# Earlier second projection in the attention start-up, and a routing-table build shared between the Scalar and Vector engines

A Trainium2 kernel in raw Bass, reviewed for correctness before it was run.

## The reference

~~~python
import numpy as np
import jax
import jax.numpy as jnp
def _softmax(x, axis=-1):
    return jax.nn.softmax(x, axis=axis)
def _gelu(x):
    return jax.nn.gelu(x, approximate=True)
def _silu(x):
    return jax.nn.silu(x)
def _sigmoid(x):
    return jax.nn.sigmoid(x)
def _layernorm(x, axis=-1, eps=1e-05):
    m = jnp.mean(x, axis=axis, keepdims=True)
    v = jnp.var(x, axis=axis, keepdims=True)
    return (x - m) / jnp.sqrt(v + eps)
def _scatter_add(tgt, idx, src, axis=0):
    return tgt.at[idx].add(src)
def _segment_sum(src, seg, n):
    return jax.ops.segment_sum(src, seg, n)
kernel_name = 'mk_hybrid_d1_jaxref_r4_891d67'
def setup_inputs(seed: int=0):
    np.random.seed(seed)
    _w = jnp.asarray
    def _L0_attn_a_setup():
        import jax, jax.numpy as jnp
        import numpy as np
        from math import log2, floor
        HEADS = 16
        DIM_HEAD = 64
        SCALE = DIM_HEAD ** (-0.5)
        def _get_slopes(heads):
            def pow2_slopes(n):
                start = 2 ** (-2 ** (-(log2(n) - 3)))
                return [start * start ** i for i in range(n)]
            if log2(heads).is_integer():
                return pow2_slopes(heads)
            c = 2 ** floor(log2(heads))
            return pow2_slopes(c) + pow2_slopes(2 * c)[0::2][:heads - c]
        key = jax.random.key(seed)
        k1, k2, k3 = jax.random.split(key, 3)
        b, n, dim = (2, 512, 256)
        inner = HEADS * DIM_HEAD
        x = jax.random.normal(k1, (b, n, dim), dtype=jnp.float32)
        w_qkv = jax.random.normal(k2, (dim, 3 * inner), dtype=jnp.float32) * dim ** (-0.5)
        w_out = jax.random.normal(k3, (inner, dim), dtype=jnp.float32) * inner ** (-0.5)
        b_out = jnp.zeros((dim,), dtype=jnp.float32)
        return {'x': x, 'w_qkv': w_qkv, 'w_out': w_out, 'b_out': b_out}
    _L0_attn_a_in = _L0_attn_a_setup()
    def _L0_attn_b_setup():
        import jax, jax.numpy as jnp
        import numpy as np
        INF_APPROX = 1e+30
        ROTARY_BASE = 10000.0
        D_HEAD = 128
        def _rope(x, base=ROTARY_BASE):
            _, length, _, width = x.shape
            half = width // 2
            positions = jnp.arange(length, dtype=x.dtype)
            dims = jnp.arange(half, dtype=x.dtype)
            ang_freqs = jnp.power(base, -dims / half)
            radians = positions[:, None] * ang_freqs[None, :]
            cos = jnp.cos(radians)[None, :, None, :]
            sin = jnp.sin(radians)[None, :, None, :]
            even, odd = jnp.split(x, 2, axis=-1)
            return jnp.concatenate([even * cos - odd * sin, even * sin + odd * cos], axis=-1)
        key = jax.random.key(seed)
        k1, k2, k3, k4, k5 = jax.random.split(key, 5)
        B, T, M, H, D = (2, 1024, 256, 8, 128)
        n_layer = 24
        x = jax.random.normal(k1, (B, T, M), dtype=jnp.float32)
        std_qkv = M ** (-0.5)
        std_o = (M * 2 * n_layer) ** (-0.5)
        w_aq = jnp.zeros((M, H, D), dtype=jnp.float32)
        w_ak = std_qkv * jax.random.normal(k3, (M, H, D), dtype=jnp.float32)
        w_av = std_qkv * jax.random.normal(k4, (M, H, D), dtype=jnp.float32)
        w_ao = std_o * jax.random.normal(k5, (H, D, M), dtype=jnp.float32)
        return {'x': x, 'w_aq': w_aq, 'w_ak': w_ak, 'w_av': w_av, 'w_ao': w_ao}
    _L0_attn_b_in = _L0_attn_b_setup()
    def _L0_ffn_setup():
        import jax, jax.numpy as jnp
        import numpy as np
        B, S, D = (2, 256, 256)
        E, K, I = (8, 2, 256)
        LIMIT = 7.0
        ALPHA = 1.702
        def _swiglu(t, limit):
            glu = jnp.minimum(t[..., ::2], limit)
            lin = jnp.clip(t[..., 1::2], -limit, limit)
            return glu * jax.nn.sigmoid(ALPHA * glu) * (lin + 1.0)
        key = jax.random.key(seed)
        k0, k1, k2, k3 = jax.random.split(key, 4)
        return {'x': jax.random.normal(k0, (B, S, D), jnp.float32), 'norm_w': jnp.ones((D,), jnp.float32), 'gate_w': jax.random.normal(k1, (E, D), jnp.float32) / np.sqrt(D).astype(np.float32), 'gate_b': jnp.zeros((E,), jnp.float32), 'mlp1_w': jax.random.normal(k2, (E, 2 * I, D), jnp.float32) / np.sqrt(D).astype(np.float32), 'mlp1_b': jnp.zeros((E, 2 * I), jnp.float32), 'mlp2_w': jax.random.normal(k3, (E, D, I), jnp.float32) / np.sqrt(I).astype(np.float32), 'mlp2_b': jnp.zeros((E, D), jnp.float32)}
    _L0_ffn_in = _L0_ffn_setup()
    _d = {'L0_attn_a_x': _L0_attn_a_in['x'], 'L0_attn_a_w_qkv': _L0_attn_a_in['w_qkv'], 'L0_attn_a_w_out': _L0_attn_a_in['w_out'], 'L0_attn_a_b_out': _L0_attn_a_in['b_out'], 'L0_attn_b_w_aq': _L0_attn_b_in['w_aq'], 'L0_attn_b_w_ak': _L0_attn_b_in['w_ak'], 'L0_attn_b_w_av': _L0_attn_b_in['w_av'], 'L0_attn_b_w_ao': _L0_attn_b_in['w_ao'], 'L0_ffn_norm_w': _L0_ffn_in['norm_w'], 'L0_ffn_gate_w': _L0_ffn_in['gate_w'], 'L0_ffn_gate_b': _L0_ffn_in['gate_b'], 'L0_ffn_mlp1_w': _L0_ffn_in['mlp1_w'], 'L0_ffn_mlp1_b': _L0_ffn_in['mlp1_b'], 'L0_ffn_mlp2_w': _L0_ffn_in['mlp2_w'], 'L0_ffn_mlp2_b': _L0_ffn_in['mlp2_b']}
    _x0 = _d['L0_attn_a_x']
    _d['L0_attn_a_x'] = jax.random.normal(jax.random.fold_in(jax.random.key(seed), 1), (8, 512, 256), dtype=_x0.dtype)
    del _x0
    return _d
def reference(L0_attn_a_x, L0_attn_a_w_qkv, L0_attn_a_w_out, L0_attn_a_b_out, L0_attn_b_w_aq, L0_attn_b_w_ak, L0_attn_b_w_av, L0_attn_b_w_ao, L0_ffn_norm_w, L0_ffn_gate_w, L0_ffn_gate_b, L0_ffn_mlp1_w, L0_ffn_mlp1_b, L0_ffn_mlp2_w, L0_ffn_mlp2_b):
    def _L0_attn_a_ref(x, w_qkv, w_out, b_out):
        import jax, jax.numpy as jnp
        import numpy as np
        from math import log2, floor
        HEADS = 16
        DIM_HEAD = 64
        SCALE = DIM_HEAD ** (-0.5)
        def _get_slopes(heads):
            def pow2_slopes(n):
                start = 2 ** (-2 ** (-(log2(n) - 3)))
                return [start * start ** i for i in range(n)]
            if log2(heads).is_integer():
                return pow2_slopes(heads)
            c = 2 ** floor(log2(heads))
            return pow2_slopes(c) + pow2_slopes(2 * c)[0::2][:heads - c]
        b, n, _ = x.shape
        qkv = x @ w_qkv
        q, k, v = jnp.split(qkv, 3, axis=-1)
        def to_heads(t):
            return t.reshape(b, n, HEADS, DIM_HEAD).transpose(0, 2, 1, 3)
        q, k, v = map(to_heads, (q, k, v))
        q = q * SCALE
        sim = jnp.einsum('bhid,bhjd->bhij', q, k)
        slopes = jnp.asarray(_get_slopes(HEADS), dtype=sim.dtype)[:, None, None]
        i = jnp.arange(n)
        rel = -jnp.abs(i[None, :] - i[:, None]).astype(sim.dtype)
        sim = sim + rel[None, :, :] * slopes
        causal = jnp.triu(jnp.ones((n, n), dtype=bool), 1)
        mask_value = -jnp.finfo(sim.dtype).max
        sim = jnp.where(causal, mask_value, sim)
        attn = jax.nn.softmax(sim, axis=-1)
        out = jnp.einsum('bhij,bhjd->bhid', attn, v)
        out = out.transpose(0, 2, 1, 3).reshape(b, n, HEADS * DIM_HEAD)
        return out @ w_out + b_out
    def _L0_attn_b_ref(x, w_aq, w_ak, w_av, w_ao):
        import jax, jax.numpy as jnp
        import numpy as np
        INF_APPROX = 1e+30
        ROTARY_BASE = 10000.0
        D_HEAD = 128
        def _rope(x, base=ROTARY_BASE):
            _, length, _, width = x.shape
            half = width // 2
            positions = jnp.arange(length, dtype=x.dtype)
            dims = jnp.arange(half, dtype=x.dtype)
            ang_freqs = jnp.power(base, -dims / half)
            radians = positions[:, None] * ang_freqs[None, :]
            cos = jnp.cos(radians)[None, :, None, :]
            sin = jnp.sin(radians)[None, :, None, :]
            even, odd = jnp.split(x, 2, axis=-1)
            return jnp.concatenate([even * cos - odd * sin, even * sin + odd * cos], axis=-1)
        B, T, M = x.shape
        q = jnp.einsum('btm,mhd->bthd', x, w_aq)
        k = jnp.einsum('btm,mhd->bthd', x, w_ak)
        v = jnp.einsum('btm,mhd->bthd', x, w_av)
        q = _rope(q)
        k = _rope(k)
        s = jnp.einsum('bihd,bjhd->bhij', q, k) / D_HEAD
        i = jnp.arange(T)[:, None]
        j = jnp.arange(T)[None, :]
        mask = (i < j).astype(x.dtype)[None, None, :, :]
        s = s - jnp.asarray(INF_APPROX, x.dtype) * mask
        p = jax.nn.softmax(s, axis=-1)
        o = jnp.einsum('bhij,bjhd->bihd', p, v)
        r = jnp.einsum('bihd,hdm->bim', o, w_ao)
        return r
    def _L0_ffn_ref(x, norm_w, gate_w, gate_b, mlp1_w, mlp1_b, mlp2_w, mlp2_b):
        import jax, jax.numpy as jnp
        import numpy as np
        B, S, D = (2, 256, 256)
        E, K, I = (8, 2, 256)
        LIMIT = 7.0
        ALPHA = 1.702
        def _swiglu(t, limit):
            glu = jnp.minimum(t[..., ::2], limit)
            lin = jnp.clip(t[..., 1::2], -limit, limit)
            return glu * jax.nn.sigmoid(ALPHA * glu) * (lin + 1.0)
        eps = jnp.finfo(x.dtype).eps
        h = x * jax.lax.rsqrt(jnp.mean(x * x, axis=-1, keepdims=True) + eps) * norm_w
        flat = h.reshape(-1, D)
        logits = flat @ gate_w.T + gate_b
        vals, idx = jax.lax.top_k(logits, K)
        wts = jax.nn.softmax(vals, axis=-1)
        t1 = jnp.einsum('td,efd->tef', flat, mlp1_w) + mlp1_b
        act = _swiglu(t1, LIMIT)
        y = jnp.einsum('tei,edi->ted', act, mlp2_w) + mlp2_b
        sel = jnp.take_along_axis(y, idx[:, :, None], axis=1)
        out = jnp.sum(sel * wts[:, :, None], axis=1).reshape(x.shape)
        return x + out
    x = L0_attn_a_x
    x = x + _L0_attn_a_ref(_layernorm(x, axis=-1), L0_attn_a_w_qkv, L0_attn_a_w_out, L0_attn_a_b_out)
    x = x + _L0_ffn_ref(_layernorm(x, axis=-1), L0_ffn_norm_w, L0_ffn_gate_w, L0_ffn_gate_b, L0_ffn_mlp1_w, L0_ffn_mlp1_b, L0_ffn_mlp2_w, L0_ffn_mlp2_b)
    x = x + _L0_attn_b_ref(_layernorm(x, axis=-1), L0_attn_b_w_aq, L0_attn_b_w_ak, L0_attn_b_w_av, L0_attn_b_w_ao)
    x = x + _L0_ffn_ref(_layernorm(x, axis=-1), L0_ffn_norm_w, L0_ffn_gate_w, L0_ffn_gate_b, L0_ffn_mlp1_w, L0_ffn_mlp1_b, L0_ffn_mlp2_w, L0_ffn_mlp2_b)
    return x
_drawn_inputs = setup_inputs
def setup_inputs(seed=0):
    import zlib
    import numpy as np
    out = dict(_drawn_inputs(seed))
    spreads = {'L0_attn_a_b_out': (0.0, 0.1),
     'L0_attn_b_w_aq': (0.0, 0.8),
     'L0_ffn_norm_w': (1.0, 0.2),
     'L0_ffn_gate_b': (0.0, 0.1),
     'L0_ffn_mlp1_b': (0.0, 0.1),
     'L0_ffn_mlp2_b': (0.0, 0.1)}
    factors = {'L0_attn_b_w_ak': 8.0}
    for name, (base, spread) in spreads.items():
        noise = np.random.default_rng([zlib.crc32(name.encode()), seed]).standard_normal(out[name].shape)
        drawn = base * np.exp(spread * noise) if base else spread * noise
        out[name] = jnp.asarray(drawn.astype(out[name].dtype))
    for name, factor in factors.items():
        out[name] = (out[name] * factor).astype(out[name].dtype)
    return out
~~~

## The kernel before

This version passed the check below.

Parts that the change does not touch are left out, as marked.

~~~python
from contextlib import ExitStack
from math import log2
import numpy as np
import concourse.bass as bass
from concourse import mybir
F32 = mybir.dt.float32
F32R = mybir.dt.float32r
I32 = mybir.dt.int32
U32 = mybir.dt.uint32
ALU = mybir.AluOpType
ACT = mybir.ActivationFunctionType
AX = mybir.AxisListType.X
NB, N, D = 8, 512, 256
TT = N // 128
NT = NB * TT
E, HID = 8, 256
NS = 2 * NT + E - 1
NSP = 72
WIDE = 1280
OFF = [0, 128, 384, 768]
PTO = [0, 512, 1024, 896]
LIMIT, ALPHA = 7.0, 1.702
C_ID, C_IOTA, C_TRI, C_P, C_TOK, C_I8 = 0, 128, 256, 384, 385, 417
C_N = 432
# ... lines 25 to 55 left out
def program(nc, T):
    ctx = ExitStack()
    PE, AC, DV, PO, SP = Queue(), Queue(), Queue(), Queue(), Queue()
    sems = {}
    def S(name, step=1):
        if name not in sems:
            sems[name] = Sem(ctx.enter_context(nc.semaphore(name)), step)
# ... lines 63 to 65 left out
    def dram(name, shape):
        return nc.dram_tensor(name, shape, F32).ap()
    with ctx:
        def sb(name, shape, dt=F32, c=ctx):
            return c.enter_context(nc.sbuf_tensor(name, shape, dt))
        bank = [ctx.enter_context(nc.psum_tensor(f"bank{i}", [128, 512], F32)) for i in range(8)]
# ... lines 72 to 91 left out
        WO = sb("WO", [128, 8, D])
# ... lines 93 to 140 left out
        def attention(ph, start, t_prev):
            A = ph == 0
            HU = 2 if A else 1
            KD = 64 if A else 128
            NU = NB * 8
# ... lines 146 to 148 left out
            with c:
                tab = b("tab", [128, 16, 512]) if A else b("tab", [128, 3, 512])
                NX = 2 if A else 3
                X = b("X", [128, NX, TT, D])
# ... lines 153 to 156 left out
                V = b("V", [128, 2, TT, 512])
                NP = 3 if A else 2
                P = b("P", [128, NP, WIDE])
                PT = b("PT", [128, 2, WIDE])
                OT = b("OT", [128, 8, 512])
# ... lines 162 to 209 left out
                B_Q, B_S, B_T, B_O, B_M = (0, 1), (2, 3), (4, 5), 6, 7
# ... lines 211 to 318 left out
                def proj_qk(u, j, later=False):
                    bt, p = divmod(u, 8)
                    k = u % 2
                    H, L = ((Qh, Ql), (Kh, Kl))[j]
# ... lines 323 to 353 left out
                    else:
                        rope()
                def proj(u, early=lambda: None, later=False):
                    if u % 4 == 0:
                        early()
# ... lines 359 to 375 left out
                def scores(h, between=()):
# ... lines 377 to 382 left out
                    for t in reversed(range(TT)):
# ... lines 384 to 386 left out
                        ts = slice(t * 128, w)
                        tp = mm3(bank[s][:, 0:w], Qh[r, k, ts], Ql[r, k, ts], Kh[r, k, 0:w], Kl[r, k, 0:w],
                                 True, True, S("m_s"), t_q[u], bank_free[s])
                        v = DV.go(lambda e, s=s, w=w, t=t: e.tensor_tensor_reduce(
                            out=P[:, pb, OFF[t]:OFF[t] + w], in0=bank[s][:, 0:w], in1=tb[:, 512 - w:512], scale=1.0,
                            scalar=-3e38, op0=ALU.add, op1=ALU.max, accum_out=mx[:, pb, t:t + 1]),
                            tp, t_tab[h % 16 // 4 if A else 0], p_used.get(h - NP), sig=S("v_mx"))
                        bank_free[s] = [v]
                        if lows and h > 1 and t == (1 if A else 3):
                            lows.pop(0)()
                        if between:
                            between.pop(0)()
                        tick()
                    qk_used[u] = tp
                    sc = 0.125 if A else 1.0 / 128
                    t_nm[h] = DV.go(lambda e: e.tensor_scalar(nm[:, pb], mx[:, pb], -sc, None, ALU.mult), v, sig=S("v_nm"))
                t_nm, lows = {}, []
                def exps(h):
                    pb = h % NP
                    sc = 0.125 if A else 1.0 / 128
                    for t in range(TT):
                        ps = P[:, pb, OFF[t]:OFF[t] + (t + 1) * 128]
                        a = AC.go(lambda e, ps=ps, t=t: e.activation(ps, ps, ACT.Exp, bias=nm[:, pb, t:t + 1], scale=sc,
                                                                     accum_out=rs[:, pb, t:t + 1]), t_nm[h], sig=S("a_exp"))
                    p_exp[h] = a
                def scale(h):
                    pb = h % NP
                    r = DV.go(lambda e: e.reciprocal(rc[:, pb], rs[:, pb]), p_exp[h], sig=S("v_rc"))
                    for t in range(TT):
                        ps = P[:, pb, OFF[t]:OFF[t] + (t + 1) * 128]
                        v = DV.go(lambda e, ps=ps, t=t: e.tensor_scalar(ps, ps, rc[:, pb, t:t + 1], None, ALU.mult),
                                  r, sig=S("v_sc"))
                    p_ready[h] = v
                def flip(h):
# ... lines 421 to 423 left out
                    def part(cs):
# ... lines 425 to 427 left out
                        for cc in cs:
                            for t in range(cc, TT):
                                lastone = cc == cs[-1] and t == TT - 1
                                tp = PE.go(lambda e, at=at, s=s, t=t, cc=cc: e.transpose(
                                    bank[s][:, at:at + 128], P[:, pb, OFF[t] + cc * 128:OFF[t] + cc * 128 + 128], ident),
                                    p_ready[h], bank_free[s], sig=S("m_t") if lastone else None)
                                at += 128
                        dst = PT[:, pt, PTO[cs[0]]:PTO[cs[0]] + at]
                        x = AC.go(lambda e: e.copy(dst, bank[s][:, 0:at]), tp, pt_used.get(h - 2), sig=S("a_pt"))
                        bank_free[s] = [x]
                        p_used[h] = tp
                        pt_ready[h].append(x)
                    return [lambda cs=cs: part(cs) for cs in ((0,), (1, 3), (2,))]
                def attend(u):
                    bt, p = divmod(u, 8)
                    g = u // 4
                    vk = g % 2
                    o = bank[B_O]
                    for cc in range(TT):
                        for hl in range(HU):
# ... lines 448 to 451 left out
                            lastone = cc == TT - 1 and hl == HU - 1
                            tp = PE.go(lambda e, out=out, cc=cc, col=col, h=h, w=w: e.matmul(
                                out, V[:, vk, cc, col:col + KD], PT[:, h % 2, PTO[cc]:PTO[cc] + w],
                                start=cc == 0, stop=cc == TT - 1), pt_ready[h], t_v[g], bank_free[B_O],
# ... lines 456 to 458 left out
                    if u % 4 == 3:
                        v_used[g] = tp
                    a = AC.go(lambda e: e.copy(OT[:, p], o[:]), tp, ot_used.get(bt - 1), sig=S("a_o"))
                    bank_free[B_O] = [a]
                    t_ot[(bt, p)] = a
                t_ot = {}
                t_x1 = {}
                def outproj(bt, half):
                    for t2 in range(2):
                        t = half * 2 + t2
                        for ch in range(8):
                            tp = PE.go(lambda e, t=t, t2=t2, ch=ch: e.matmul(
                                bank[B_M][:, t2 * 256:t2 * 256 + 256], OT[:, ch, t * 128:(t + 1) * 128], WO[:, ch],
                                start=ch == 0, stop=ch == 7), t_ot[(bt, ch)], t_wo, bank_free[B_M],
                                sig=S("m_y") if t2 == 1 and ch == 7 else None)
# ... lines 474 to 476 left out
                def add_x(bt, half, tp):
                    k = bt % NX
                    v = DV.go(lambda e: e.tensor_tensor(X[:, k, 2 * half:2 * half + 2], bank[B_M][:].rearrange(
                        "p (t d) -> p t d", t=2), X[:, k, 2 * half:2 * half + 2], ALU.add), tp, t_xpre[bt], sig=S("v_x1"))
                    bank_free[B_M] = [v]
# ... lines 482 to 485 left out
                def gate_norm(bt):
                    k = bt % NX
                    tn = yield from norm(1, lambda t: X[:, k, t], xl, t_x1[bt], (xn_used if A else xl_used)[0])
                    for t in range(TT):
                        ta = AC.go(lambda e, t=t: e.activation(xs[:, t], xl[:, t], ACT.Square,
                                                               accum_out=ss[:, t:t + 1]), tn, hold["xs"], sig=S("a_ss"))
                    tg = PO.go(lambda e: e.tensor_scalar(ves[:, 1], ss[:], 1.0 / D, float(np.finfo(np.float32).eps),
                                                         ALU.mult, ALU.add), ta, sig=S("p_v2"))
                    tg = PO.go(lambda e: e.tensor_tensor(r2[:], ves[:, 1], mhalf[:], ALU.pow), tg, sig=S("p_r2"))
                    for _ in range(6 if A else 3):
                        yield
                    yield
                    for t in range(TT):
                        th = DV.go(lambda e, t=t: e.scalar_tensor_tensor(hh[:, t], xl[:, t], r2[:, t:t + 1], nw[:],
                                                                         ALU.mult, ALU.mult), tg, hold["hh"], t_gw, sig=S("v_h"))
                        if t % 2:
                            yield
# ... lines 503 to 511 left out
                def gate_flip(bt, kc):
                    need(t_hh, bt)
                    tp = transpose4(hh, kc, t_hh[bt])
                    a = AC.go(lambda e: e.copy(hT[:, kc], bank[B_M][:]), tp, hold["hT"], sig=S("a_hT"))
                    bank_free[B_M] = [a]
                    t_hT[bt] = a
                    if kc == 1:
                        hold["hh"] = hold["hh"] + [tp]
                def gate_top(bt):
                    for t in range(TT):
                        for kc in range(2):
                            tp = PE.go(lambda e, t=t, kc=kc: e.matmul(
                                bank[B_M][:, t * E:(t + 1) * E], hT[:, kc, t * 128:(t + 1) * 128], gw[:, kc],
                                start=kc == 0, stop=kc == 1), t_hT[bt], t_gw, bank_free[B_M],
                                sig=S("m_lg") if t == TT - 1 and kc == 1 else None)
                    hold["hT"] = tp
                    v = DV.go(lambda e: e.tensor_tensor(lg[:], bank[B_M][:, 0:TT * E].rearrange("p (t k) -> p t k", k=E),
                                                        gb[:].rearrange("p (a k) -> p a k", a=1).broadcast_to(
                                                            [128, TT, E]), ALU.add), tp, t_gw, hold["lg"], sig=S("v_lg"))
                    bank_free[B_M] = [v]
                    jobs.insert(0, top(bt, v))
                def top(bt, v):
                    yield
                    for t in range(TT):
                        v1 = DV.go(lambda e, t=t: e.max(v8[:, t], lg[:, t]), v, sig=S("v_m8"))
                    yield
                    for t in range(TT):
                        v2 = DV.go(lambda e, t=t: e.max_index(i8[:, t], v8[:, t], lg[:, t]), v1, sig=S("v_i8"))
                    yield
                    v2 = DV.go(lambda e: e.tensor_copy(if8[:], i8[:]), v2, sig=S("v_if"))
                    v3 = DV.go(lambda e: e.tensor_tensor(dv[:], v8[:, :, 1], v8[:, :, 0], ALU.subtract), v1, sig=S("v_dv"))
                    g0 = bt * TT
                    io = cst[:, C_I8:C_I8 + E].rearrange("p (a k) -> p a k", a=1).broadcast_to([128, TT, E])
                    for j, M in enumerate((M1, M2)):
                        m = DV.go(lambda e, j=j, M=M: e.tensor_tensor(
                            M[:, g0:g0 + TT], io, if8[:, :, j:j + 1].broadcast_to([128, TT, E]), ALU.is_equal),
                            v2, sig=S("v_M"))
                    a = AC.go(lambda e: e.activation(dv[:], dv[:], ACT.Exp), v3, sig=S("a_ev"))
                    yield
                    yield
                    v4 = DV.go(lambda e: e.tensor_scalar(w1[:, g0:g0 + TT], dv[:], 1.0, None, ALU.add), a, sig=S("v_w"))
                    v5 = DV.go(lambda e: e.reciprocal(w1[:, g0:g0 + TT], w1[:, g0:g0 + TT]), v4, sig=S("v_w"))
                    v6 = DV.go(lambda e: e.tensor_tensor(w2[:, g0:g0 + TT], w1[:, g0:g0 + TT], dv[:], ALU.mult), v5,
                               sig=S("v_w"))
                    hold["lg"] = v6
                    t_M[bt] = m
                t_M = {}
                if not A:
                    jobs.append(gather_y(0))
                jobs.append(load_x(0))
                jobs.append(pre(0))
                xpose(0, 0)
                xpose(0, 1)
                if A:
                    for _ in range(6):
                        next(weights)
                proj(0)
                if not A:
                    rope_split(0)
                while lows:
                    lows.pop(0)()
                for h in range(HU):
                    scores(h)
                    exps(h)
                if A:
                    for _ in weights:
                        pass
                    bias_rows()
                proj(1)
                while lows:
                    lows.pop(0)()
                if A:
                    proj_qk(2, 0)
                if not A:
                    rope_split(1)
                for h in range(HU):
                    scale(h)
                PF = 2 if A else 3
                for u in range(NU):
                    bt, p = divmod(u, 8)
                    nx = bt + 1 < NB
                    if A and p == 2 and nx:
                        jobs.append(load_x(bt + 1))
                    if not A and bt >= 1:
                        if p == 0:
                            outproj(bt - 1, 0)
                        elif p == PF + 1:
                            gate_top(bt - 1)
                    for hl in range(HU):
                        h = u * HU + hl
                        n = h + HU
                        more = [lambda: xpose(bt + 1, 1)] if A and p == 5 and hl == 1 and nx else []
                        if n < NU * HU:
                            fl = flip(h)
                            scores(n, fl[:1] + more + fl[1:])
                        else:
                            for f in flip(h):
                                f()
                        if not A:
                            tick()
                            if u >= 1 and u + 2 < NU:
                                rope_split(u + 2)
                        if n < NU * HU:
                            exps(n)
                        if A and HU <= n - 1 < NU * HU:
                            scale(n - 1)
                        if A and u % 4 == 2 and u + 2 < NU:
                            proj_v(u + 2, (2 * hl, 2 * hl + 1))
                        if A and u + 2 + hl < NU:
                            proj_qk(u + 2 + hl, 1 - hl)
                        if A and p == 5 and hl == 0 and nx:
                            xpose(bt + 1, 0)
                        if A and p == 0 and bt >= 1:
                            outproj(bt - 1, hl)
                        if A and p == PF and bt >= 1 and hl == 0:
                            gate_flip(bt - 1, 0)
                    if not A and p == 0 and bt >= 1:
                        outproj(bt - 1, 1)
                    if p == 0 and bt >= 1:
                        jobs.insert(0, gate_norm(bt - 1))
                    if not A and u == 0:
                        jobs += [gather_y(1), load_x(1), pre(1)]
                    if not A and bt >= 1 and p == PF:
                        gate_flip(bt - 1, 0)
                    if u == 0 and not A:
                        proj(2)
                        rope_split(2)
                    early = (lambda: scale(n)) if not A and n < NU * HU else (lambda: None)
                    if A:
                        pass
                    elif u + 3 < NU:
                        proj(u + 3, early)
                    else:
                        early()
# ... lines 646 to 650 left out
                    if A and p == 2 and nx:
                        jobs.append(pre(bt + 1))
                    if not A and p == 4 and nx:
                        xpose(bt + 1, 0)
                    if u == (NU - 3 if A else NU - 4):
                        t_raw[ph] = load_raw(ph, xT_used[0])
                    if A:
                        tick()
                    attend(u)
                    tick()
                    if not A and p == 4 and nx:
                        xpose(bt + 1, 1)
                    if not A and p == 5 and bt + 2 < NB:
                        jobs += [gather_y(bt + 2), load_x(bt + 2), pre(bt + 2)]
                bt = NB - 1
                outproj(bt, 0)
                outproj(bt, 1)
                jobs.append(gate_norm(bt))
                gate_flip(bt, 0)
                gate_flip(bt, 1)
                gate_top(bt)
                need(t_M, bt)
                t_M = t_M[bt]
            ends = [S(n) for n in sems if n[0] in "mavpd"]
            return [(s, s.n) for s in ends if s.n], t_M
        def experts(ph, t_end, t_M, last):
            c = ExitStack()
            def b(name, shape, dt=F32):
                return sb(f"{name}f_{ph}", shape, dt, c)
            with c:
                W1h = b("W1h", [128, E, 2, 512], F32R)
                W1l = b("W1l", [128, E, 2, 512], F32R)
                W2 = b("W2", [128, E, 2, D])
                BR = b("BR", [2, E * 768], F32R)
                on2 = b("on2", [2, 128], F32R)
                Ms = b("Ms", [128, NT, E])
                Tt = b("Tt", [128, NT, E])
                inc = b("inc", [128, NT, E])
                tmp = b("tmp", [128, NT, E])
                tm2 = b("tm2", [128, NT, E])
                one = b("one", [128, NT])
                n8 = b("n8", [128, 4, E])
                ni = b("ni", [128, E], I32)
                dF = b("dF", [128, 2, NT])
                ia = b("ia", [128, 2, NT], I32)
                fa = b("fa", [128, 2, NT])
                fb = b("fb", [128, 2, NT])
                ob = b("ob", [128, 4, 128], F32R)
                oa = b("oa", [128, 4, NSP], F32R)
                se = b("se", [1, NSP, E])
                ef = b("ef", [1, NSP])
                G = b("G", [128, 4, D])
                XTh = b("XTh", [128, 2, 2, 128], F32R)
                XTl = b("XTl", [128, 2, 2, 128], F32R)
                gl = b("gl", [128, 2, HID])
                li = b("li", [128, 2, HID])
                sg = b("sg", [128, 2, HID])
                ac = b("ac", [128, 2, HID])
                AT = b("AT", [128, 2, 2, 128])
                Y = b("Y", [128, 2, D])
                for q in (PE, AC, DV, PO, SP):
                    q.wait(t_end)
                v = DV.go(lambda e: e.tensor_tensor(Ms[:], M1[:], M2[:], ALU.add), t_M, sig=S("r_v"))
                flat = Ms[:].rearrange("p t k -> p (t k)")
                ones = b("ones", [128, 128])
                vo = DV.go(lambda e: e.memset(ones[:], 1.0), sig=S("r_v"))
                von = DV.go(lambda e: e.memset(one[:], 1.0), sig=S("r_v"))
                PE.go(lambda e: e.matmul(bank[0][:, 0:256], cst[:, C_TRI:C_TRI + 128], flat, start=True, stop=True), v, vo)
                t_rk = PE.go(lambda e: e.matmul(bank[1][:, 0:256], ones[:], flat, start=True, stop=True), sig=S("r_m"))
                v = DV.go(lambda e: e.tensor_copy(Tt[:].rearrange("p t k -> p (t k)"), bank[1][:, 0:256]), t_rk, sig=S("r_v"))
                for k in range(E):
                    vs = DV.go(lambda e, k=k: e.tensor_tensor_scan(inc[:, :, k], one[:], Tt[:, :, k], 0.0,
                                                                  ALU.mult, ALU.add), v, von, sig=S("r_v"))
                v1 = DV.go(lambda e: e.tensor_scalar(n8[:, 0], inc[:, NT - 1], 127.0, None, ALU.add), vs, sig=S("r_v"))
                v1 = DV.go(lambda e: e.tensor_copy(ni[:], n8[:, 0]), v1, sig=S("r_v"))
                v1 = DV.go(lambda e: e.tensor_single_scalar(ni[:], ni[:], 7, ALU.arith_shift_right), v1, sig=S("r_v"))
                v1 = DV.go(lambda e: e.tensor_copy(n8[:, 1], ni[:]), v1, sig=S("r_v"))
                v1 = DV.go(lambda e: e.tensor_tensor_scan(n8[:, 2], one[:, 0:E], n8[:, 1], 0.0, ALU.mult, ALU.add), v1,
                           sig=S("r_v"))
                t_inc = v1
                v1 = DV.go(lambda e: e.tensor_tensor(n8[:, 3], n8[:, 2], n8[:, 1], ALU.subtract), v1, sig=S("r_v"))
                v1 = DV.go(lambda e: e.tensor_scalar(n8[:, 3], n8[:, 3], 128.0, None, ALU.mult), v1, sig=S("r_v"))
                v2 = DV.go(lambda e: e.tensor_tensor(tmp[:], inc[:], Tt[:], ALU.subtract), vs, sig=S("r_v"))
                v2 = DV.go(lambda e: e.tensor_tensor(tmp[:].rearrange("p t k -> p (t k)"), bank[0][:, 0:256],
                                                     tmp[:].rearrange("p t k -> p (t k)"), ALU.add), v2, sig=S("r_v"))
                v2 = DV.go(lambda e: e.tensor_tensor(tmp[:], tmp[:], n8[:, 3:4].broadcast_to([128, NT, E]), ALU.add),
                           v2, v1, sig=S("r_v"))
                for j, M in enumerate((M1, M2)):
                    v3 = DV.go(lambda e, M=M: e.tensor_tensor(tm2[:], M[:], tmp[:], ALU.mult), v2, sig=S("r_v"))
                    v2 = DV.go(lambda e, j=j: e.reduce_sum(dF[:, j], tm2[:], AX), v3, sig=S("r_v"))
                v2 = DV.go(lambda e: e.tensor_copy(dI[:], dF[:]), v2, sig=S("r_v"))
                t_dI = v2
                v2 = DV.go(lambda e: e.tensor_single_scalar(ia[:], dI[:], 7, ALU.arith_shift_right), v2, sig=S("r_v"))
                v2 = DV.go(lambda e: e.tensor_copy(fa[:], ia[:]), v2, sig=S("r_v"))
                v2 = DV.go(lambda e: e.scalar_tensor_tensor(fb[:], fa[:], -128.0, dF[:], ALU.mult, ALU.add), v2, sig=S("r_v"))
                v4 = DV.go(lambda e: e.tensor_tensor(
                    se[:], cst[0:1, C_IOTA:C_IOTA + NSP].rearrange("p (s a) -> p s a", a=1).broadcast_to([1, NSP, E]),
                    n8[0:1, 2:3, :].broadcast_to([1, NSP, E]), ALU.is_ge), t_inc, sig=S("r_v"))
                v4 = DV.go(lambda e: e.reduce_sum(ef[:], se[:], AX), v4, sig=S("r_v"))
                v4 = DV.go(lambda e: e.tensor_scalar(ef[:], ef[:], float(E - 1), None, ALU.min), v4, sig=S("r_v"))
                t_et = DV.go(lambda e: e.tensor_copy(etab[:], ef[:]), v4, sig=S("r_v"))
                ob_free = [None] * 4
                for g in range(2 * NT):
                    t, j = divmod(g, 2)
                    k = g % 4
                    x = DV.go(lambda e, k=k, t=t, j=j: e.tensor_scalar(ob[:, k], cst[:, C_IOTA:C_IOTA + 128],
                                                                       fb[:, j, t:t + 1], None, ALU.is_equal),
                              v2, ob_free[k], sig=S("r_ob"))
                    y = DV.go(lambda e, k=k, t=t, j=j: e.tensor_scalar(
                        oa[:, k], cst[:, C_IOTA:C_IOTA + NSP], fa[:, j, t:t + 1], cst[:, C_TOK + t:C_TOK + t + 1],
                        ALU.is_equal, ALU.mult), v2, ob_free[k], sig=S("r_oa"))
                    ob_free[k] = PE.go(lambda e, k=k, g=g: e.matmul(bank[2][:, 0:NSP], ob[:, k], oa[:, k],
                                                                    start=g == 0, stop=g == 2 * NT - 1), x, y, sig=S("r_id"))
                t_idx = DV.go(lambda e: e.tensor_copy(idx[:], bank[2][:, 0:NSP]), ob_free[k], sig=S("r_v"))
                tbr = dma(BR[:].bitcast(F32), bD, "d_BR")
                von2 = DV.go(lambda e: e.tensor_copy(on2[:], ones[0:2, :]), vo, sig=S("r_v"))
                raw, raw_w2 = t_raw[ph]
                tw = []
                for k in range(E):
                    W1f = [w[:, k].rearrange("p a b -> p (a b)") for w in (W1h, W1l)]
                    a = AC.go(lambda e, k=k, W1f=W1f: e.copy(W1f[0], raw1[:, k]), raw[k // 4], sig=S("a_w1"))
                    g = PO.go(lambda e, k=k, W1f=W1f: e.tensor_tensor(W1f[1], raw1[:, k], W1f[0].bitcast(F32),
                                                                    ALU.subtract), a, raw[k // 4], sig=S("p_w1"))
                    tw = [a, g]
                tw2 = dma(W2[:].rearrange("p x k n -> p (x k n)"), raw2, "d_w2", raw_w2)
                more = iter(()) if last else split_weights(1, [stage[:, i] for i in range(2)], [t_end, t_end], [tw, tw2])
                g_free, t_g = {}, {}
                xt_free, t_xt = {}, {}
                gl_free, t_ac = {}, {}
                at_free, y_free = {}, {}
                bf = {i: [t_idx] for i in range(8)}
                B1, BX, BA, BY = (0, 1), (2, 3), (4, 5), (6, 7)
                y_out = yD[ph].rearrange("(s p) d -> s p d", p=128)
                t_yd = []
                def gather(a):
                    t_g[a] = PO.go(lambda e: e.indirect_dma_start(G[:, a % 4], None, hD[ph], bass.IndirectOffsetOnAxis(
                        ap=idx[:, a:a + 1], axis=0)), t_idx, g_free.get(a - 4), sig=S(f"d_g{a % 4}", 16))
                def flip_x(a):
                    k = a % 2
                    bk = bank[BX[k]]
                    for kc in range(2):
                        tp = PE.go(lambda e, kc=kc: e.transpose(bk[:, kc * 128:(kc + 1) * 128],
                                                               G[:, a % 4, kc * 128:(kc + 1) * 128], ident),
                                   t_g[a], bf[BX[k]], sig=S("f_x") if kc else None)
                    g_free[a] = tp
                    src = bk[:, 0:256].rearrange("p (a b) -> p a b", a=2)
                    x = AC.go(lambda e: e.copy(XTh[:, k], src), tp, xt_free.get(a - 2), sig=S("a_fx"))
                    y = DV.go(lambda e: e.tensor_tensor(XTl[:, k], src, XTh[:, k].bitcast(F32), ALU.subtract), x,
                              xt_free.get(a - 2), sig=S("v_fx"))
                    bf[BX[k]] = [y]
                    t_xt[a] = [x, y]
                def up(a):
                    k = a % 2
                    bk = bank[B1[k]]
                    PE.wait(t_et, tw, tbr, von2, t_xt[a], bf[B1[k]])
                    def f(e):
                        r = e.value_load(etab[0:1, a:a + 1], min_val=0, max_val=E - 1)
                        ex = bass.ds(r, 1)
                        bias = BR[:, 0:E * 512].rearrange("q (x n) -> q x n", x=E)
                        e.matmul(bk[:], on2[:], bias[:, ex].rearrange("q x n -> q (x n)"), start=True, stop=False)
                        for kc in range(2):
                            wh = W1h[:, ex, kc].rearrange("p x n -> p (x n)")
# ... lines 813 to 816 left out
                        return i
                    tp = PE.go(f, sig=S("f_up"))
                    xt_free[a] = tp
                    g = DV.go(lambda e: e.tensor_scalar(gl[:, k], bk[:, 0:HID], LIMIT, None, ALU.min), tp, gl_free.get(a - 2),
                              sig=S("v_gl"))
                    s = AC.go(lambda e: e.activation(sg[:, k], gl[:, k], ACT.Sigmoid, scale=ALPHA), g, gl_free.get(a - 2),
                              sig=S("a_sg"))
                    l = DV.go(lambda e: e.tensor_scalar(li[:, k], bk[:, HID:2 * HID], LIMIT, -LIMIT, ALU.min, ALU.max), tp,
                              gl_free.get(a - 2), sig=S("v_li"))
                    bf[B1[k]] = [l]
                    m = DV.go(lambda e: e.scalar_tensor_tensor(li[:, k], li[:, k], 1.0, gl[:, k], ALU.add, ALU.mult), l, g,
                              sig=S("v_lg2"))
                    m = DV.go(lambda e: e.tensor_tensor(ac[:, k], li[:, k], sg[:, k], ALU.mult), m, s, at_free.get(a - 2),
                              sig=S("v_ac"))
                    gl_free[a] = m
                    t_ac[a] = m
                t_at = {}
                def flip_a(a):
                    k = a % 2
                    bk = bank[BA[k]]
                    for kc in range(2):
                        tp = PE.go(lambda e, kc=kc: e.transpose(bk[:, kc * 128:(kc + 1) * 128],
                                                               ac[:, k, kc * 128:(kc + 1) * 128], ident),
                                   t_ac[a], bf[BA[k]], sig=S("f_a") if kc else None)
                    at_free[a] = tp
                    src = bk[:, 0:256].rearrange("p (a b) -> p a b", a=2)
                    x = AC.go(lambda e: e.copy(AT[:, k], src), tp, t_dn.get(a - 2), sig=S("a_at"))
                    bf[BA[k]] = [x]
                    t_at[a] = x
                t_dn = {}
                def down(a):
                    k = a % 2
                    bk = bank[BY[k]]
                    PE.wait(tw2, t_at[a], bf[BY[k]])
                    def f(e):
                        r = e.value_load(etab[0:1, a:a + 1], min_val=0, max_val=E - 1)
                        ex = bass.ds(r, 1)
                        bias = BR[:, E * 512:E * 768].rearrange("q (x n) -> q x n", x=E)
                        e.matmul(bk[:, 0:D], on2[:], bias[:, ex].rearrange("q x n -> q (x n)"), start=True, stop=False)
                        for kc in range(2):
                            i = e.matmul(bk[:, 0:D], AT[:, k, kc], W2[:, ex, kc].rearrange("p x n -> p (x n)"),
                                         start=False, stop=kc == 1)
                        return i
                    tp = PE.go(f, sig=S("f_dn"))
                    t_dn[a] = tp
                    x = AC.go(lambda e: e.copy(Y[:, k], bk[:, 0:D]), tp, y_free.get(a - 2), sig=S("a_y"))
                    bf[BY[k]] = [x]
                    y_free[a] = dma(y_out[a], Y[:, k], f"d_y{k}", x)
# ... lines 865 to 871 left out
                for a in range(NS):
                    flip_a(a)
                    if a % 4 == 3:
                        next(more, None)
                    if a == 52 and not last:
                        wo_free[0] = dma(WO[:], T["wo"][1], "d_wo1")
                    if a + 3 < NS:
# ... lines 879 to 885 left out
                if last:
# ... lines 887 to 890 left out
                    outv = T["out"].rearrange("b (t p) d -> (b t) p d", p=128)
                    for g in range(NT):
                        s = g % 4
                        tx = dma(xr[:, s], prev[g], f"d_xr{s}", o_free[s])
# ... lines 895 to 898 left out
                        x = DV.go(lambda e, s=s, g=g: e.scalar_tensor_tensor(
                            xr[:, s], yg[:, s, 0], w1[:, g:g + 1], xr[:, s], ALU.mult, ALU.add), tx, ty, sig=S("v_fin"))
                        x = DV.go(lambda e, s=s, g=g: e.scalar_tensor_tensor(
                            xr[:, s], yg[:, s, 1], w2[:, g:g + 1], xr[:, s], ALU.mult, ALU.add), x, sig=S("v_fin"))
                        o_free[s] = AC.go(lambda e, s=s, g=g: e.dma_start(outv[g], xr[:, s]), x, sig=S(f"d_out{s}", 16))
                    SP.wait(o_free)
                    AC.wait(o_free)
            ends = [(s, s.n) for n, s in sems.items() if s.n]
            return ends, t_yd
# ... lines 908 to 916 left out
        def _(e):
            AC.play(e)
        @block.vector
        def _(e):
# ... lines 921 to 925 left out
        def _(e):
            PE.play(e)
def constants():
    f = np.float32
    cst = np.zeros((128, C_N), f)
    p = np.arange(128)
    cst[:, C_ID:C_ID + 128] = np.eye(128)
    cst[:, C_IOTA:C_IOTA + 128] = p[None, :]
    cst[:, C_TRI:C_TRI + 128] = p[:, None] < p[None, :]
    cst[:, C_P] = p
    cst[:, C_TOK:C_TOK + NT] = np.arange(NT)[None, :] * 128 + p[:, None]
    cst[:, C_I8:C_I8 + 8] = np.arange(8)[None, :]
    start = 2 ** (-2 ** (-(log2(16) - 3)))
    slopes = np.array([start * start ** i for i in range(16)], f)
# ... lines 940 to 953 left out
def kernel(**inputs):
# ... lines 955 to 980 left out
    for name, a in arrays.items():
        a = _np.ascontiguousarray(a)
        feed[f"in_{name}"] = a
        t[name] = nc.dram_tensor(f"in_{name}", a.shape, _mybir.dt.from_np(a.dtype), kind="ExternalInput").ap()
    t["out"] = nc.dram_tensor("out_0", (NB, N, D), F32, kind="ExternalOutput").ap()
# ... lines 986 to 992 left out
~~~

## The change

The prologue of each attention phase now issues `proj(1)` before the first scores, so that TensorE has projection work early and the later steps need only `proj_qk(2, 0)` or `rope_split(1)`. In the expert phase, the 64 one-hot pairs that build the slot-to-token table are divided. Two of every three stationary operands come from ScalarE as `Relu(tok - tok*|iota - fb|)`, while VectorE makes the plain one-hot and all of the remaining third. The ring grows to six slots, the scratch borrows the gather buffer `G`, and the `etab` chain moves behind the table so that gathers can start sooner.

~~~diff
--- before.py
+++ after.py
@@ -567,8 +567,9 @@
                         next(weights)
                 proj(0)
                 if not A:
                     rope_split(0)
+                proj(1)
                 while lows:
                     lows.pop(0)()
                 for h in range(HU):
                     scores(h)
@@ -576,14 +577,10 @@
                 if A:
                     for _ in weights:
                         pass
                     bias_rows()
-                proj(1)
-                while lows:
-                    lows.pop(0)()
-                if A:
                     proj_qk(2, 0)
-                if not A:
+                else:
                     rope_split(1)
                 for h in range(HU):
                     scale(h)
                 PF = 2 if A else 3
@@ -694,13 +691,16 @@
                 dF = b("dF", [128, 2, NT])
                 ia = b("ia", [128, 2, NT], I32)
                 fa = b("fa", [128, 2, NT])
                 fb = b("fb", [128, 2, NT])
-                ob = b("ob", [128, 4, 128], F32R)
-                oa = b("oa", [128, 4, NSP], F32R)
+                nf = b("nf", [128, 2, NT])
+                ntok = b("ntok", [128, NT])
+                ob = b("ob", [128, 6, 128], F32R)
+                oa = b("oa", [128, 6, NSP], F32R)
                 se = b("se", [1, NSP, E])
                 ef = b("ef", [1, NSP])
                 G = b("G", [128, 4, D])
+                ab = G[:].rearrange("p s (h n) -> p (s h) n", n=128)
                 XTh = b("XTh", [128, 2, 2, 128], F32R)
                 XTl = b("XTl", [128, 2, 2, 128], F32R)
                 gl = b("gl", [128, 2, HID])
                 li = b("li", [128, 2, HID])
@@ -713,8 +713,10 @@
                 v = DV.go(lambda e: e.tensor_tensor(Ms[:], M1[:], M2[:], ALU.add), t_M, sig=S("r_v"))
                 flat = Ms[:].rearrange("p t k -> p (t k)")
                 ones = b("ones", [128, 128])
                 vo = DV.go(lambda e: e.memset(ones[:], 1.0), sig=S("r_v"))
+                t_nt = DV.go(lambda e: e.tensor_scalar(ntok[:], cst[:, C_TOK:C_TOK + NT], -1.0, None, ALU.mult),
+                             sig=S("r_v"))
                 von = DV.go(lambda e: e.memset(one[:], 1.0), sig=S("r_v"))
                 PE.go(lambda e: e.matmul(bank[0][:, 0:256], cst[:, C_TRI:C_TRI + 128], flat, start=True, stop=True), v, vo)
                 t_rk = PE.go(lambda e: e.matmul(bank[1][:, 0:256], ones[:], flat, start=True, stop=True), sig=S("r_m"))
                 v = DV.go(lambda e: e.tensor_copy(Tt[:].rearrange("p t k -> p (t k)"), bank[1][:, 0:256]), t_rk, sig=S("r_v"))
@@ -742,27 +744,39 @@
                 t_dI = v2
                 v2 = DV.go(lambda e: e.tensor_single_scalar(ia[:], dI[:], 7, ALU.arith_shift_right), v2, sig=S("r_v"))
                 v2 = DV.go(lambda e: e.tensor_copy(fa[:], ia[:]), v2, sig=S("r_v"))
                 v2 = DV.go(lambda e: e.scalar_tensor_tensor(fb[:], fa[:], -128.0, dF[:], ALU.mult, ALU.add), v2, sig=S("r_v"))
+                t_fb = DV.go(lambda e: e.tensor_scalar(nf[:], fb[:], -1.0, None, ALU.mult), v2, sig=S("r_v"))
+                ob_free = [None] * 6
+                tokc = [cst[:, C_TOK + t:C_TOK + t + 1] for t in range(NT)]
+                for g in range(2 * NT):
+                    t, j = divmod(g, 2)
+                    k = g % 6
+                    if g % 3:
+                        x = AC.go(lambda e, k=k, t=t, j=j: e.activation(ab[:, k], cst[:, C_IOTA:C_IOTA + 128], ACT.Abs,
+                                                                        bias=nf[:, j, t:t + 1]), t_fb, ob_free[k],
+                                  sig=S("r_ab"))
+                        x = AC.go(lambda e, k=k, t=t: e.activation(ob[:, k], ab[:, k], ACT.Relu, scale=ntok[:, t:t + 1],
+                                                                   bias=tokc[t]), x, t_nt, ob_free[k], sig=S("r_oc"))
+                        y = DV.go(lambda e, k=k, t=t, j=j: e.tensor_scalar(
+                            oa[:, k], cst[:, C_IOTA:C_IOTA + NSP], fa[:, j, t:t + 1], None, ALU.is_equal), v2, ob_free[k],
+                            sig=S("r_oa"))
+                    else:
+                        x = DV.go(lambda e, k=k, t=t, j=j: e.tensor_scalar(ob[:, k], cst[:, C_IOTA:C_IOTA + 128],
+                                                                           fb[:, j, t:t + 1], None, ALU.is_equal),
+                                  v2, ob_free[k], sig=S("r_ob"))
+                        y = DV.go(lambda e, k=k, t=t, j=j: e.tensor_scalar(
+                            oa[:, k], cst[:, C_IOTA:C_IOTA + NSP], fa[:, j, t:t + 1], tokc[t], ALU.is_equal, ALU.mult),
+                            v2, ob_free[k], sig=S("r_oa"))
+                    ob_free[k] = PE.go(lambda e, k=k, g=g: e.matmul(bank[2][:, 0:NSP], ob[:, k], oa[:, k],
+                                                                    start=g == 0, stop=g == 2 * NT - 1), x, y, sig=S("r_id"))
+                t_idx = DV.go(lambda e: e.tensor_copy(idx[:], bank[2][:, 0:NSP]), ob_free[k], sig=S("r_v"))
                 v4 = DV.go(lambda e: e.tensor_tensor(
                     se[:], cst[0:1, C_IOTA:C_IOTA + NSP].rearrange("p (s a) -> p s a", a=1).broadcast_to([1, NSP, E]),
                     n8[0:1, 2:3, :].broadcast_to([1, NSP, E]), ALU.is_ge), t_inc, sig=S("r_v"))
                 v4 = DV.go(lambda e: e.reduce_sum(ef[:], se[:], AX), v4, sig=S("r_v"))
                 v4 = DV.go(lambda e: e.tensor_scalar(ef[:], ef[:], float(E - 1), None, ALU.min), v4, sig=S("r_v"))
                 t_et = DV.go(lambda e: e.tensor_copy(etab[:], ef[:]), v4, sig=S("r_v"))
-                ob_free = [None] * 4
-                for g in range(2 * NT):
-                    t, j = divmod(g, 2)
-                    k = g % 4
-                    x = DV.go(lambda e, k=k, t=t, j=j: e.tensor_scalar(ob[:, k], cst[:, C_IOTA:C_IOTA + 128],
-                                                                       fb[:, j, t:t + 1], None, ALU.is_equal),
-                              v2, ob_free[k], sig=S("r_ob"))
-                    y = DV.go(lambda e, k=k, t=t, j=j: e.tensor_scalar(
-                        oa[:, k], cst[:, C_IOTA:C_IOTA + NSP], fa[:, j, t:t + 1], cst[:, C_TOK + t:C_TOK + t + 1],
-                        ALU.is_equal, ALU.mult), v2, ob_free[k], sig=S("r_oa"))
-                    ob_free[k] = PE.go(lambda e, k=k, g=g: e.matmul(bank[2][:, 0:NSP], ob[:, k], oa[:, k],
-                                                                    start=g == 0, stop=g == 2 * NT - 1), x, y, sig=S("r_id"))
-                t_idx = DV.go(lambda e: e.tensor_copy(idx[:], bank[2][:, 0:NSP]), ob_free[k], sig=S("r_v"))
                 tbr = dma(BR[:].bitcast(F32), bD, "d_BR")
                 von2 = DV.go(lambda e: e.tensor_copy(on2[:], ones[0:2, :]), vo, sig=S("r_v"))
                 raw, raw_w2 = t_raw[ph]
                 tw = []
~~~

## The check

The check is the build for the chip, then a run in the instruction-level simulator with its race detector on. The run must end, and the outputs must be finite and agree with the reference within bounds. The ways it can end:

A. it passes
B. a data race: two accesses to the same memory (SBUF, PSUM or DRAM) that nothing orders, a PSUM bank conflict among them
C. a semaphore race: a wait that different increments can meet, or an increment or clear that is not ordered with a wait and can change what the wait sees
D. deadlock or hang: instructions wait on each other for ever, whether the build finds the cycle, the simulator stops, or the run times out
E. NaN or inf turns up in an output or on the way
F. wrong values: finite, but they differ from the reference by more than the check allows
G. a read of memory that was never written or still holds another tile's data, or an access out of bounds
H. the build refuses the kernel: no space, an operand or instruction that the hardware rules do not allow, or a check of the builder such as low-precision accumulation
I. the chip stops the program with an error

## The review, before the run

**Arithmetic of the ScalarE one-hot.** `nf` is `-fb`, so the first activation gives `|iota - fb|`, an integer from 0 to 127. The second gives `relu(ntok*d + tok)`. That is `tok` at d = 0 and `relu(tok*(1-d))` = 0 at d ≥ 1. The largest product is 4095·127 ≈ 520k, below 2^24, so fp32 is exact. Token 0 contributes 0 either way.

`oa` is then a plain 0/1 mask, so each product equals the old one. The token id moves from the moving F32R operand to the stationary one. It is the same dtype, which already held 4095 exactly. Abs and Relu are filler in every table set (the Trainium skill, "ScalarE: Activation LUTs"), and per-partition scale and bias operands are allowed.

**Ring of six.** `k = g % 6`, and 6 is a multiple of 3. Slots 0 and 3 are therefore always VectorE's, and slots 1, 2, 4 and 5 always have ScalarE writing `ob`. Both writers wait on `ob_free[k]`, the matmul of g-6. Relu waits on Abs through `x` and on `t_nt`; Abs waits on `t_fb`. The matmul waits on the last `x` (`r_oc` or `r_ob`) and on `y`. `r_ab` and `r_oc` are raised by ScalarE only, in order, so no wait is ambiguous. No cycle exists: every wait points at g-6 or at earlier VectorE or ScalarE work.

**`ab` over `G`.** The view is [128, 8, 128], of which six slots are used. Reuse of `ab[:, k]` follows Relu(g-6), then matmul g-6, then `ob_free[k]`. The first `gather` waits on `t_idx`, which follows matmul 63. Every Relu was consumed by an earlier matmul, so the DMA into `G` is ordered after all scratch use. Earlier owners of these bytes are covered by `q.wait(t_end)`.

**Moved `etab` chain.** `up` waits explicitly on `t_et`. `down` follows `up` on the same queue. `gather` needs only `t_idx`. Bank 2 is reused only behind `bf = [t_idx]`.

**Space.** `nf` adds 256 B, `ntok` 128 B, `ob` 1024 B and `oa` 576 B, about 2 KB per partition. The visible expert tensors come to about 137 KiB before the change. If the attention weights and raw expert weights share one region, the total is about 206 KiB of about 208 usable. That is tight but seems to fit, and overlaying `ab` avoids another 3 KB.

**Prologue, phase B.** `proj(0); rope_split(0); proj(1)` matches the proven `proj(2); rope_split(2); proj(3)` at u = 0. Later trips already place a `scores` between a projection and its `rope_split`.

**Prologue, phase A.** Unit 1 needs q and k columns 128–255. Six weight steps precede `proj(0)`, which presumably needs a 512-column V block. With at most 17 `next(more)` calls for a whole set, a piece is probably wide enough to cover unit 1 too. `scores(0)` and `scores(1)` read buffer `k = 0` while `proj(1)` writes `k = 1`.

**Least trusted place.** `proj(1)` now runs before `while lows: lows.pop(0)()`. If `proj_qk` in phase A defers the low-part subtraction, and that subtraction reads the projection bank and only then updates `bank_free`, trouble follows. Two closures from unit 0 would still hold banks 0 and 1 when unit 1's matmuls are emitted. Those matmuls would wait on a stale ticket and overwrite the bank beside the pending VectorE read.

In the steady loop at most one closure is pending, and consecutive `proj_qk` calls alternate `j`, so that loop never tests this case. The body of `proj_qk` is left out, so the suspicion cannot be closed. A `later` flag that defaults to False may mean the subtraction is issued at once. Both units are drained before any score reads them, so missing low parts are not a concern.

Chances: A 0.54, B 0.27, C 0.02, D 0.02, E 0.01, F 0.03, G 0.03, H 0.07, I 0.01.

Forecast: A

## The result

The version failed with a data race.

~~~text
PsumBankConflict: PSUM bank conflict (core 0): Activation READ(bank0) and the earlier PE WRITE(bank0) both use PSUM bank 0, partitions 0-31, and nothing orders them: the earlier instruction is PE instruction #50 and engine Activation is only synchronized with PE instructions through #38. Two engines may not access one 2048-byte PSUM bank within the same 32-partition quadrant at the same time, reads included and whether or not their bytes overlap (here partitions 0-127 on PE and 0-127 on Activation): the bank is one single-ported RAM per partition and the hardware does not arbitrate. On trn2 the NEFF runs to completion and NRT reports TRAINIUM_NC_ERROR_TYPE_PSUM_COLLISION (NRT_EXEC_COMPLETED_WITH_ERR, code 1004), a colliding read can return corrupted data and a colliding Activation or DVE write is mostly dropped; measured for every pairing of a PE write, an Activation read or write and a DVE read or write in one block, clean across quadrants and across banks. Order the two with a semaphore wait, or put them on different banks. (neuron-cc's scheduler fences such pairs, in a pass concourse does not run; Tile serializes the accesses to each PSUM bank.)
Prior Instruction I-16866 :  PE Matmult out=[dt.float32@bank0_set:[[512, 128], [1, 512]]] in=[dt.float32r@xTh_0_set+512:[[1024, 128], [1, 512]], dt.float32r@Wl_set+3200:[[6144, 128], [1, 128]]] start_tensor_calc=False stop_tensor_calc=True tile_size=(128, 128) tile_position=(0, 0)  update:S[m_qk]++1
Current Instruction I-735 : ACT TensorCopy wait:S[m_qk]>=1 out=[dt.float32r@q0_0_set:[[1024, 128], [1, 512]]] in=[dt.float32@bank0_set:[[512, 128], [1, 512]]]  update:S[a_qk]++1
Prior Instruction Traceback:
  File 
~~~

## The repair

A later version passed the same check. Against the failing version:

~~~diff
--- before.py
+++ after.py
@@ -562,18 +562,20 @@
                 jobs.append(pre(0))
                 xpose(0, 0)
                 xpose(0, 1)
                 if A:
                     for _ in range(6):
                         next(weights)
                 proj(0)
                 if not A:
                     rope_split(0)
+                while lows:
+                    lows.pop(0)()
                 proj(1)
                 while lows:
                     lows.pop(0)()
                 for h in range(HU):
                     scores(h)
                     exps(h)
                 if A:
                     for _ in weights:
                         pass
~~~

## Why

**The fault.** The change moves `proj(1)` in front of the drain `while lows: lows.pop(0)()`. Before the change, `proj(0)` was followed by that drain, then the first scores, then `proj(1)` and a second drain. After it, both units are projected before `lows` is drained at all.

The projections use `B_Q, B_S, B_T, B_O, B_M = (0, 1), (2, 3), (4, 5), 6, 7`, so they have two banks. `proj(0)` and `proj(1)` together make q and k for two units, which is four groups. A third group must therefore reuse a bank, and the release of its first result may still be pending in `lows`.

**The two instructions in the message.** The Activation instruction copies bank 0 into `q0_0_set` at offset 0. Its row of 1024 fits two 512-wide buffers, so this is buffer k = 0, the q of unit 0. It waits for `S[m_qk]>=1`, the first q/k projection group, and that reaches PE instruction #38.

The PE instruction is #50, the closing matmul of a group (`stop_tensor_calc=True`, `update:S[m_qk]++1`). Its weight operand starts at `Wl_set+3200` in a row of 6144. The reference has 3 · 16 · 64 = 3072 qkv columns, and 256 input features make two halves, so 6144 fits and 3200 = 3072 + 128. That is the second half, column 128. A phase A unit takes `HU` · `KD` = 2 · 64 = 128 columns, so in natural column order column 128 begins the q of unit 1.

**Order of events.**
1. Unit 0's q group is issued into bank 0.
2. Its release of the bank is not yet recorded, because the work that records it waits in `lows`.
3. `proj(1)` is emitted. The wait on `bank_free` is taken from the table as it stands at emission, so it cannot name unit 0's reader of bank 0.
4. PE writes unit 1's q into bank 0 with nothing holding it back for unit 0's copy. The copy itself waits only for the first group, so neither engine is ordered against the other.

The body of `proj_qk` is left out. That `lows` carries the release is inferred from the visible drains and confirmed by the repair.

**The repair.** Two lines are added between `rope_split(0)` and `proj(1)`: `while lows:` and `lows.pop(0)()`. The deferred work of unit 0 is now emitted first, so `proj(1)` picks up waits that name unit 0's last readers. This is a cure: it puts a real wait between the copy and the overwrite, and hides nothing from the checker. The drain after `proj(1)` stays and serves unit 1.

The repair leaves everything else as it was, and the repaired version passed. `proj(1)` before the first scores, the `else: rope_split(1)` branch, the ring of six, the scratch over `G`, the ScalarE one-hots and the moved `etab` chain are therefore not the cause.

**Not settled.** It is not shown whether the Activation copy itself sits in `lows` or is emitted at once with only the release deferred. Nor is it shown whether bank 1 had the same conflict, or whether phase B, which takes the `rope()` path, was exposed.

## On a chip

It could do harm on a chip: the Trainium skill, "PSUM — Partial Sum Buffer", states that a TensorE write and a ScalarE read of one bank and quadrant at the same time raise `PSUM_COLLISION` (status 1004), and that colliding reads mostly return wrong data. Even when the two accesses miss each other in time, nothing stops unit 1's product from replacing unit 0's q before the copy reads it; that follows from the tool message and the code, and was not run on a chip.

## The review in hindsight

The review found the place and the mechanism, named `proj(1)` before the drain as least trusted, and still forecast A. It gave B 0.27.

The step that went wrong is "A `later` flag that defaults to False may mean the subtraction is issued at once." This let a default with an unseen effect reopen a suspicion that the printed lines largely settle. The old prologue called `proj(0)` and `proj(1)` with that default, and after each call it ran `while lows: lows.pop(0)()`. A drain after each of those two calls is strong evidence that such calls can leave work in `lows`, above all in phase A, where the prologue calls no `rope_split`.

The diff leaves one of those two drains and none between the two projections. Four groups on the two banks that `B_Q` names then force a reuse before the drain. Only whether the release is deferred too rests on the unseen body.

"Both units are drained before any score reads them" was right for the readers of the projected values. It does not bear on the next writer of the bank, which the review had already named as the danger. The review also guessed a VectorE reader, while the reported one is the ScalarE copy; the missing order is the same.

Its checks of the routing table, the ring of six and the overlay of `G` held: the repaired version keeps them and passes.

## What to carry to other kernels

When emission fills a table such as `bank_free`, a deferred closure that records the release defers the release as well as the work. Before moving a producer ahead of a drain, count the groups emitted since the last drain against the banks they rotate over; more groups than banks means a stale wait wherever the release is among the deferred work. Check the next writer of each bank as well as the readers of the result, and treat an existing drain as evidence that something is pending there.
